# Layer-norm centering and scaling in the main pipeline moved from GpSimd to VectorE, with new entries in the stage schedule

A Trainium2 kernel in raw Bass, reviewed for correctness before it was run.

## The reference

~~~python
import numpy as np
import jax
import jax.numpy as jnp
def _softmax(x, axis=-1):
    return jax.nn.softmax(x, axis=axis)
def _gelu(x):
    return jax.nn.gelu(x, approximate=True)
def _silu(x):
    return jax.nn.silu(x)
def _sigmoid(x):
    return jax.nn.sigmoid(x)
def _layernorm(x, axis=-1, eps=1e-05):
    m = jnp.mean(x, axis=axis, keepdims=True)
    v = jnp.var(x, axis=axis, keepdims=True)
    return (x - m) / jnp.sqrt(v + eps)
def _scatter_add(tgt, idx, src, axis=0):
    return tgt.at[idx].add(src)
def _segment_sum(src, seg, n):
    return jax.ops.segment_sum(src, seg, n)
kernel_name = 'mk_adj_preln_d4_adj_r2_8bc050'
def setup_inputs(seed: int=0):
    np.random.seed(seed)
    _w = jnp.asarray
    def _rec_inputs():
        import jax
        import jax.numpy as jnp
        _gk = jax.random.key(seed)
        x = -0.0002928 + 1 * jax.random.normal(jax.random.fold_in(_gk, 1), (32, 256, 128), jnp.float32)
        _w = (1.0 + jnp.arange(256, dtype=jnp.float32)) ** (-0.5)
        _w = _w / _w.mean()
        _pij = jnp.clip(0.03125 * _w[:, None] * _w[None, :], 0.0, 1.0)
        _a = jax.random.uniform(jax.random.fold_in(_gk, 2), (32, 256, 256)) < _pij
        adj = _a.astype(jnp.int32)
        return (x, adj)
    x, adj = _rec_inputs()
    def _L0_gnn_setup():
        import jax, jax.numpy as jnp
        import numpy as np
        ALPHA = 0.2
        NEG_BIG = -9000000000000000.0
        key = jax.random.key(seed)
        k1, k2, k3, k4 = jax.random.split(key, 4)
        B, N, Fin, Fout = (8, 1024, 128, 128)
        h = jax.random.normal(k1, (B, N, Fin), dtype=jnp.float32)
        adj = jax.random.randint(k2, (B, N, N), 0, 2, dtype=jnp.int32)
        W = jax.random.normal(k3, (Fin, Fout), dtype=jnp.float32) * 0.05
        a = jax.random.normal(k4, (2 * Fout, 1), dtype=jnp.float32) * 0.05
        return {'h': h, 'adj': adj, 'W': W, 'a': a}
    _L0_gnn_all = _L0_gnn_setup()
    _L0_gnn_in = {k: v for k, v in _L0_gnn_all.items() if k in ('W', 'a')}
    del _L0_gnn_all
    def _L1_gnn_setup():
        import jax, jax.numpy as jnp
        import numpy as np
        NEG_INF = -9000000000000000.0
        LEAKY_SLOPE = 0.2
        key = jax.random.key(seed)
        k1, k2, k3, k4, k5, k6 = jax.random.split(key, 6)
        B, N, D = (256, 200, 128)
        hidden = jax.random.normal(k1, (B, N, D), dtype=jnp.float32)
        adj = jax.random.randint(k2, (B, N, N), 0, 5, dtype=jnp.int32)
        a0 = jax.random.normal(k3, (D,), dtype=jnp.float32)
        a1 = jax.random.normal(k4, (D,), dtype=jnp.float32)
        a2 = jax.random.normal(k5, (D,), dtype=jnp.float32)
        a3 = jax.random.normal(k6, (D,), dtype=jnp.float32)
        return {'hidden': hidden, 'adj': adj, 'a0': a0, 'a1': a1, 'a2': a2, 'a3': a3}
    _L1_gnn_all = _L1_gnn_setup()
    _L1_gnn_in = {k: v for k, v in _L1_gnn_all.items() if k in ('a0', 'a1', 'a2', 'a3')}
    del _L1_gnn_all
    def _L2_gnn_setup():
        import jax, jax.numpy as jnp
        import numpy as np
        B, N, D_IN, D_OUT, R = (8, 1024, 128, 128, 4)
        key = jax.random.key(seed)
        k1, k2, k3, k4 = jax.random.split(key, 4)
        x = jax.random.normal(k1, (B, N, D_IN), dtype=jnp.float32)
        adj = jnp.zeros((1,), dtype=jnp.float32)
        relation = jax.random.randint(k2, (B, N, N), 0, R + 1, dtype=jnp.int32)
        weight = jax.random.normal(k3, (R, D_IN, D_OUT), dtype=jnp.float32) * 0.05
        bias = jax.random.normal(k4, (D_OUT,), dtype=jnp.float32) * 0.05
        return {'x': x, 'adj': adj, 'relation': relation, 'weight': weight, 'bias': bias}
    _L2_gnn_all = _L2_gnn_setup()
    _L2_gnn_in = {k: v for k, v in _L2_gnn_all.items() if k in ('adj', 'weight', 'bias')}
    del _L2_gnn_all
    def _L3_gnn_setup():
        import jax, jax.numpy as jnp
        import numpy as np
        ALPHA = 0.2
        NEG_BIG = -9000000000000000.0
        key = jax.random.key(seed)
        k1, k2, k3, k4 = jax.random.split(key, 4)
        B, N, Fin, Fout = (16, 512, 128, 128)
        h = jax.random.normal(k1, (B, N, Fin), dtype=jnp.float32)
        adj = jax.random.randint(k2, (B, N, N), 0, 2, dtype=jnp.int32)
        def xavier(k, shape, gain=1.414):
            fan_in, fan_out = (shape[0], shape[1])
            bound = gain * np.sqrt(6.0 / (fan_in + fan_out))
            return jax.random.uniform(k, shape, jnp.float32, -bound, bound)
        W = xavier(k3, (Fin, Fout))
        a = xavier(k4, (2 * Fout, 1))
        return {'h': h, 'adj': adj, 'W': W, 'a': a}
    _L3_gnn_all = _L3_gnn_setup()
    _L3_gnn_in = {k: v for k, v in _L3_gnn_all.items() if k in ('W', 'a')}
    del _L3_gnn_all
    return {'x': x, 'adj': adj, 'L0_gnn_W': _L0_gnn_in['W'], 'L0_gnn_a': _L0_gnn_in['a'], 'L1_gnn_a0': _L1_gnn_in['a0'], 'L1_gnn_a1': _L1_gnn_in['a1'], 'L1_gnn_a2': _L1_gnn_in['a2'], 'L1_gnn_a3': _L1_gnn_in['a3'], 'L2_gnn_adj': _L2_gnn_in['adj'], 'L2_gnn_weight': _L2_gnn_in['weight'], 'L2_gnn_bias': _L2_gnn_in['bias'], 'L3_gnn_W': _L3_gnn_in['W'], 'L3_gnn_a': _L3_gnn_in['a']}
def reference(x, adj, L0_gnn_W, L0_gnn_a, L1_gnn_a0, L1_gnn_a1, L1_gnn_a2, L1_gnn_a3, L2_gnn_adj, L2_gnn_weight, L2_gnn_bias, L3_gnn_W, L3_gnn_a):
    import jax
    import jax.numpy as jnp
    def _L0_gnn_ref(h, adj, W, a):
        import jax, jax.numpy as jnp
        import numpy as np
        ALPHA = 0.2
        NEG_BIG = -9000000000000000.0
        Wh = jnp.einsum('bni,io->bno', h, W)
        Fout = W.shape[1]
        a1 = a[:Fout, 0]
        a2 = a[Fout:, 0]
        s1 = Wh @ a1
        s2 = Wh @ a2
        e = s1[:, :, None] + s2[:, None, :]
        e = jnp.where(e > 0, e, ALPHA * e)
        e = jnp.where(adj > 0, e, NEG_BIG)
        attention = jax.nn.softmax(e, axis=-1)
        h_prime = jnp.einsum('bij,bjo->bio', attention, Wh)
        return h_prime
    def _L1_gnn_ref(hidden, adj, a0, a1, a2, a3):
        import jax, jax.numpy as jnp
        import numpy as np
        NEG_INF = -9000000000000000.0
        LEAKY_SLOPE = 0.2
        def edge_score(a):
            s = jnp.einsum('bid,bjd->bij', hidden * a, hidden)
            return jax.nn.leaky_relu(s, LEAKY_SLOPE)
        e0, e1, e2, e3 = (edge_score(a0), edge_score(a1), edge_score(a2), edge_score(a3))
        alpha = jnp.where(adj == 1, e0, NEG_INF)
        alpha = jnp.where(adj == 2, e1, alpha)
        alpha = jnp.where(adj == 3, e2, alpha)
        alpha = jnp.where(adj == 4, e3, alpha)
        alpha = jax.nn.softmax(alpha, axis=-1)
        return jnp.matmul(alpha, hidden)
    def _L2_gnn_ref(x, adj, relation, weight, bias):
        import jax, jax.numpy as jnp
        import numpy as np
        B, N, D_IN, D_OUT, R = (8, 1024, 128, 128, 4)
        rel_ids = jnp.arange(1, weight.shape[0] + 1, dtype=relation.dtype)
        masks = (relation[None] == rel_ids[:, None, None, None]).astype(x.dtype)
        h = jnp.einsum('rbnm,bmd->rbnd', masks, x)
        y = jnp.einsum('rbnd,rdo->bno', h, weight)
        return y + bias
    def _L3_gnn_ref(h, adj, W, a):
        import jax, jax.numpy as jnp
        import numpy as np
        ALPHA = 0.2
        NEG_BIG = -9000000000000000.0
        Fout = W.shape[1]
        Wh = jnp.einsum('bnf,fo->bno', h, W)
        a1, a2 = (a[:Fout, 0], a[Fout:, 0])
        f1 = Wh @ a1
        f2 = Wh @ a2
        e = jax.nn.leaky_relu(f1[:, :, None] + f2[:, None, :], negative_slope=ALPHA)
        attention = jnp.where(adj > 0, e, jnp.float32(NEG_BIG))
        attention = jax.nn.softmax(attention, axis=2)
        h_prime = jnp.einsum('bij,bjo->bio', attention, Wh)
        return jax.nn.elu(h_prime)
    h = jnp.maximum(_layernorm(x, axis=-1), 0.0)
    x = x + _L0_gnn_ref(h, adj, L0_gnn_W, L0_gnn_a)
    h = jnp.maximum(_layernorm(x, axis=-1), 0.0)
    x = x + _L1_gnn_ref(h, adj, L1_gnn_a0, L1_gnn_a1, L1_gnn_a2, L1_gnn_a3)
    h = jnp.maximum(_layernorm(x, axis=-1), 0.0)
    x = x + _L2_gnn_ref(h, L2_gnn_adj, adj, L2_gnn_weight, L2_gnn_bias)
    h = jnp.maximum(_layernorm(x, axis=-1), 0.0)
    x = x + _L3_gnn_ref(h, adj, L3_gnn_W, L3_gnn_a)
    return x
_drawn_inputs = setup_inputs
def setup_inputs(seed=0):
    import zlib
    import numpy as np
    out = dict(_drawn_inputs(seed))
    spreads = {}
    factors = {'L0_gnn_a': 3.266, 'L2_gnn_bias': 3.512}
    for name, (base, spread) in spreads.items():
        noise = np.random.default_rng([zlib.crc32(name.encode()), seed]).standard_normal(out[name].shape)
        drawn = base * np.exp(spread * noise) if base else spread * noise
        out[name] = jnp.asarray(drawn.astype(out[name].dtype))
    for name, factor in factors.items():
        out[name] = (out[name] * factor).astype(out[name].dtype)
    return out
~~~

## The kernel before

This version passed the check below.

Parts that the change does not touch are left out, as marked.

~~~python
import itertools
import numpy as np
import concourse.bass as bass
from concourse import mybir
from contextlib import ExitStack
B, N, D = 32, 256, 128
P = 128
T = N // P
R = 4
EPS = 1e-5
SLOPE = 0.2
BIG = 2.0 ** 53
SLOTS = 8
ROUNDS = B // SLOTS
ALL, ATTEND, GATS, NORMED, MULTI_REL, RGCN_REL = (0, 1, 2, 3), (0, 1, 3), (0, 3), (1, 2), (1,), (2,)
NOT_LAST, NOT_MULTI, FIRST, LAST = (0, 1, 2), (0, 2, 3), (0,), (3,)
ORDER = [(layer, rnd * SLOTS + k) for rnd in range(ROUNDS) for layer in range(4) for k in range(SLOTS)]
UNIT = {unit: n for n, unit in enumerate(ORDER)}
COUNTS = {layers: list(itertools.accumulate(int(layer in layers) for layer, _ in ORDER))
          for layers in (ALL, ATTEND, GATS, NORMED, MULTI_REL, RGCN_REL, NOT_LAST, NOT_MULTI, FIRST, LAST)}
LAG_MAX = 9
def nth(layers, n):
    return COUNTS[layers][n]
def pipeline(stages):
    for s in range(len(ORDER) + LAG_MAX):
        for stage, lag, layers in stages:
            if 0 <= s - lag < len(ORDER) and ORDER[s - lag][0] in layers:
                stage(s - lag, *ORDER[s - lag])
GAT = ["stats", "aggr", "eps", "rstd", "norm", "xT", "hT", "wh", "v", "z", "relu", "e", "exp",
       "pT", "pTs", "pv", "rinv", "res"]
MULTI = (["stats", "aggr", "eps", "rstd", "norm", "h", "xT", "hT", "fill"]
         + [s + str(r) for r in range(R) for s in ("haT", "s", "pick")]
         + ["relu", "e", "exp", "pT", "pTs", "pv", "rinv", "res"])
RGCN = (["stats", "aggr", "eps", "rstd", "norm", "h"]
        + [s + str(r) for r in range(R) for s in ("m", "mh", "mhT")] + ["y", "xb", "res"])
STEPS = (["none", "rel", "relT", "masks"] + ["0" + s for s in GAT] + ["1" + s for s in MULTI]
         + ["2" + s for s in RGCN] + ["3" + s for s in GAT]
         + ["3ye", "3m", "3w", "3out"])
AT = {s: i + 1 for i, s in enumerate(STEPS)}
def gat_stack(nc, x, adj, w0, a0, m0, m1, m2, m3, w2, b2, w3, a3, out):
    f32, bf16, i32, u32 = mybir.dt.float32, mybir.dt.bfloat16, mybir.dt.int32, mybir.dt.uint32
    ALU = mybir.AluOpType
    ACT = mybir.ActivationFunctionType
# ... lines 44 to 47 left out
    with ctx:
        def sb(name, shape, dt=f32):
            return ctx.enter_context(nc.sbuf_tensor(name, shape, dt))
        def sem(name):
            return ctx.enter_context(nc.semaphore(name))
# ... lines 53 to 61 left out
        ones = sb("ones", [P, 1])
        xin = sb("xin", [P, SLOTS, T, D])
        x1 = sb("x1", [P, SLOTS, T, D])
        edges = sb("edges", [P, SLOTS, T, N], i32)
        absent = sb("absent", [P, SLOTS, T, N], bf16)
# ... lines 67 to 69 left out
        st = sb("st", [P, SLOTS, T, 6])
        mv = sb("mv", [P, SLOTS, T, 2])
        ve = sb("ve", [P, SLOTS, T])
        rs = sb("rs", [P, SLOTS, T])
        nb = sb("nb", [P, SLOTS, T])
        neg_max0 = sb("neg_max0", [P, B, T])
# ... lines 76 to 120 left out
        gout = sb("gout", [P, T, D])
        bank = [ctx.enter_context(nc.psum_tensor(f"bank{i}", [P, 512], f32)) for i in range(8)]
        ps_x = bank[0][:, 0:N]
        ps_v = bank[1][:, 0:T * (D + 2)].rearrange("p (t c) -> p t c", t=T)
        ps_z = bank[2][:, :].rearrange("p (t n) -> p t n", t=T)
        ps_p = bank[3][:, :].rearrange("p (t n) -> p t n", t=T)
        ps_o = bank[4][:, 0:T * D].rearrange("p (t d) -> p t d", t=T)
        ps_w = bank[6][:, :]
        ps_rel = bank[5][:, 0:N].bitcast(bf16).rearrange("p (t n) -> p t n", t=T)
        def bank_x(n):
            return bank[0][:, 0:N]
        def bank_v(n):
            return bank[1][:, 0:T * (D + 2)].rearrange("p (t c) -> p t c", t=T)
        def bank_edgesT(n):
            return bank[1][:, 0:N].bitcast(bf16).rearrange("p (t n) -> p t n", t=T)
        def bank_z(n):
            return bank[2 + n % 2][:, :].rearrange("p (t n) -> p t n", t=T)
        def bank_p(n):
            return bank[4 + n % 2][:, :].rearrange("p (t n) -> p t n", t=T)
        def bank_o(n):
            return bank[6 + n % 2][:, 0:T * (1 + D)].rearrange("p (t c) -> p t c", t=T)
        def row_max(layer, g, t):
            return neg_max0[:, g, t:t + 1] if layer == 0 else neg_max[:, g % SLOTS, t:t + 1]
        x_loaded = [sem(f"x_loaded{k}") for k in range(SLOTS)]
        edges_loaded = [sem(f"edges_loaded{k}") for k in range(SLOTS)]
        stored = [sem(f"stored{k}") for k in range(SLOTS)]
        absent_ready = sem("absent_ready")
        stats_ready = sem("stats_ready")
        mv_ready = sem("mv_ready")
        ve_ready = sem("ve_ready")
        rs_ready = sem("rs_ready")
        nb_ready = sem("nb_ready")
        less_mean = sem("less_mean")
        centered = sem("centered")
        rectified = sem("rectified")
        h_ready = sem("h_ready")
        hT_put = sem("hT_put")
        hT_ready = sem("hT_ready")
        haT_ready = sem("haT_ready")
        v_put = sem("v_put")
        v_ready = sem("v_ready")
        z_put = sem("z_put")
        r_ready = sem("r_ready")
        z_taken = sem("z_taken")
        p_ready = sem("p_ready")
        pT_put = sem("pT_put")
        pT_ready = sem("pT_ready")
        o_put = sem("o_put")
        rinv_ready = sem("rinv_ready")
        expy_ready = sem("expy_ready")
        elu_ready = sem("elu_ready")
        expm_ready = sem("expm_ready")
        o_taken = sem("o_taken")
        xb_ready = sem("xb_ready")
        result_ready = sem("result_ready")
        sp_passed = sem("sp_passed")
        flag_step = sem("flag_step")
        flag_ready = sem("flag_ready")
        gat_loaded = sem("gat_loaded")
        loaded = sem("loaded")
        ident_ready = sem("ident_ready")
        wT_done = sem("wT_done")
        wT_ready = sem("wT_ready")
        wa_done = sem("wa_done")
        constants = sem("constants")
# ... lines 186 to 190 left out
        G = len(STEPS)
        GAT_WEIGHTS = 6 * 16
        WEIGHTS = (R + 2) * 16
        block = ctx.enter_context(nc.Block())
        @block.sync
        def _(sp):
            for k in range(SLOTS):
                sp.dma_start(xin[:, k].rearrange("p t d -> p (t d)"), x_v[k]).then_inc(x_loaded[k], 16)
                if k == 0:
                    for i, (w, a) in enumerate(((w0, a0), (w3, a3))):
# ... lines 201 to 207 left out
            sp.dma_start(w_rel[:, :, :], w2.rearrange("r i o -> i r o")).then_inc(loaded, 16)
            sp.dma_start(bias[:, :], b2.rearrange("(o d) -> o d", o=1).to_broadcast([P, D])).then_inc(loaded, 16)
            def load(g):
                k = g % SLOTS
                sp.wait_ge(o_taken, nth(ALL, UNIT[0, g - SLOTS]))
                sp.dma_start(xin[:, k].rearrange("p t d -> p (t d)"), x_v[g]).then_inc(x_loaded[k], 16)
                sp.wait_ge(absent_ready, nth(FIRST, UNIT[0, g - SLOTS]))
                sp.dma_start(edges[:, k].rearrange("p t n -> p (t n)"), adj_v[g]).then_inc(edges_loaded[k], 16)
            def store(g):
                k = g % SLOTS
                sp.wait_ge(result_ready, nth(LAST, UNIT[3, g]))
                sp.dma_start(out_v[g], result[:, k].rearrange("p t d -> p (t d)")).then_inc(stored[k], 16)
            for rnd in range(ROUNDS):
# ... lines 221 to 225 left out
            for k in range(SLOTS):
                sp.wait_ge(stored[k], 16 * ROUNDS)
            sp.wait_ge(flag_ready, 1)
            with sp.If(sp.value_load(flag[0:1, 0:1], min_val=0, max_val=P) > 0):
                sp.sem_inc(g_step, 1)
                sp.sem_inc(g_stored, 16)
                with sp.Fori(0, B) as g:
                    sp.wait_ge(g_step, g * G + 1)
                    sp.dma_start(gx[:, :, :].rearrange("p t d -> p (t d)"), x_v[bass.ds(g, 1), :, :].rearrange("o p n -> (o p) n")).then_inc(g_loaded, 16)
                    sp.dma_start(gadj[:, :, :].rearrange("p t n -> p (t n)"), adj_v[bass.ds(g, 1), :, :].rearrange("o p n -> (o p) n")).then_inc(g_loaded, 16)
                    sp.wait_ge(g_step, g * G + G + 1)
                    sp.dma_start(out_v[bass.ds(g, 1), :, :].rearrange("o p n -> (o p) n"), gout[:, :, :].rearrange("p t d -> p (t d)")).then_inc(g_stored, 16)
                sp.wait_ge(g_stored, 16 * B + 16)
        @block.gpsimd
        def _(pool):
            pool.memset(ident[:, :], 0.0).then_inc(ident_ready, 1)
            pool.memset(ident_bf[:, :], 0.0).then_inc(ident_ready, 1)
            pool.wait_ge(ident_ready, 2)
            for m in (ident, ident_bf):
                pool.affine_select(out=m[:, :], in_=m[:, :], compare_op=ALU.not_equal, fill=1.0, base=0,
                                   pattern=[[-1, P]], channel_multiplier=1).then_inc(ident_ready, 1)
            pool.memset(minus_half[:, :], -0.5).then_inc(ident_ready, 1)
            pool.memset(ones[:, :], 1.0).then_inc(ident_ready, 1)
            pool.memset(h[:, :, :, 0:1], 1.0).then_inc(ident_ready, 1)
            pool.memset(val[:, :, :, 0:1], 1.0).then_inc(ident_ready, 1)
            pool.wait_ge(ident_ready, 8)
            def inverse_deviation(n, layer, g):
                k = g % SLOTS
                if ORDER[n] == (1, 0):
                    pool.wait_ge(loaded, WEIGHTS)
                pool.wait_ge(ve_ready, nth(ALL, n))
                pool.tensor_tensor(rs[:, k], ve[:, k], minus_half[:, :], ALU.pow).then_inc(rs_ready, 1)
            def center(n, layer, g):
                k = g % SLOTS
                pool.wait_ge(rs_ready, nth(ALL, n))
                pool.tensor_tensor(h[:, k, :, 1:], (xin if layer == 0 else x1)[:, k],
                                   mv[:, k, :, 0:1].to_broadcast([P, T, D]), ALU.subtract).then_inc(less_mean, 1)
                pool.wait_ge(less_mean, nth(ATTEND, n))
                pool.tensor_tensor(h[:, k, :, 1:], h[:, k, :, 1:],
                                   rs[:, k, :].rearrange("p (t o) -> p t o", o=1).to_broadcast([P, T, D]),
                                   ALU.mult).then_inc(centered, 1)
            def add_bias(n, layer, g):
                k = g % SLOTS
                pool.wait_ge(o_taken, nth(ALL, UNIT[1, g]))
                pool.tensor_tensor(xb[:, k], x1[:, k],
                                   bias[:, :].rearrange("p (o d) -> p o d", o=1).to_broadcast([P, T, D]),
                                   ALU.add).then_inc(xb_ready, 1)
            def add_x(n, layer, g):
                k = g % SLOTS
                pool.wait_ge(elu_ready, nth(LAST, UNIT[3, g]))
                pool.tensor_tensor(result[:, k], result[:, k], x1[:, k], ALU.add).then_inc(result_ready, 1)
            pipeline([(center, 1, MULTI_REL), (inverse_deviation, 0, RGCN_REL), (center, 1, GATS),
                            (add_bias, 0, RGCN_REL), (inverse_deviation, 0, ATTEND), (add_x, 8, LAST)])
            pool.wait_ge(flag_ready, 1)
            with pool.If(pool.value_load(flag[0:1, 0:1], min_val=0, max_val=P) > 0):
                with pool.Fori(0, B) as g:
                    for layer in range(4):
                        pool.wait_ge(g_step, g * G + AT[f"{layer}eps"])
                        pool.sem_inc(pool_passed, 1)
                        pool.tensor_scalar(gve[:, :], gmv[:, :, 1], EPS, None, ALU.add).then_inc(g_step, 1)
                        pool.wait_ge(g_step, g * G + AT[f"{layer}rstd"])
                        pool.tensor_tensor(grs[:, :], gve[:, :], minus_half[:, :], ALU.pow).then_inc(g_step, 1)
        @block.scalar
        def _(act):
            def turn(g, name):
                act.wait_ge(g_step, g * G + AT[name])
            def softmax_steps(g, layer, s1):
                turn(g, f"{layer}relu")
                for t in range(T):
                    src = ps_z[:, t, :] if s1 else gz[:, t, :]
                    last = act.activation(gr[:, t, :], src, ACT.Relu,
                                          bias=gv[:, t, D:D + 1] if s1 else 0.0, scale=(1 - SLOPE) / SLOPE)
                last.then_inc(g_step, 1)
                turn(g, f"{layer}exp")
                for t in range(T):
                    last = act.activation(gp[:, t, :], ge[:, t, :], ACT.Exp, bias=gnm[:, t:t + 1], scale=-1.0,
                                          accum_out=gsum[:, t:t + 1])
                last.then_inc(g_step, 1)
                turn(g, f"{layer}pTs")
                act.activation(gpT[:, :, :], ps_p, ACT.Copy).then_inc(g_step, 1)
            act.wait_ge(ident_ready, 8)
            act.wait_ge(wT_done, 2)
            for i in range(2):
                last = act.activation(w_gatT[i][:, :], ps_w[:, i * D:(i + 1) * D], ACT.Copy)
# ... lines 310 to 315 left out
            def normalize(n, layer, g):
                k = g % SLOTS
                act.wait_ge(nb_ready, nth(RGCN_REL, n))
                for t in range(T):
                    last = act.activation(h[:, k, t, 1:], x1[:, k, t], ACT.Relu, bias=nb[:, k, t:t + 1],
                                          scale=rs[:, k, t:t + 1])
                last.then_inc(h_ready, 1)
            def take_hT(n, layer, g):
                k = g % SLOTS
                act.wait_ge(hT_put, nth(ATTEND, n))
                act.activation(hT[:, n % 4], bank_x(n), ACT.Relu).then_inc(hT_ready, 1)
            def take_v(n, layer, g):
                k = g % SLOTS
                act.wait_ge(v_put, nth(NOT_MULTI, n))
                if layer == 2:
                    act.activation(edgesT[:, n % 2], bank_edgesT(n), ACT.Copy, bias=1.0,
                                   scale=1.0 / BIG).then_inc(v_ready, 1)
                else:
                    act.activation(val[:, k, :, 1:], bank_v(n), ACT.Copy).then_inc(v_ready, 1)
            def upper_part(n, layer, g):
                k = g % SLOTS
                act.wait_ge(z_put, nth(ALL, n))
                if layer == 1:
                    act.activation(upper[:, n % 4], bank_z(n), ACT.Relu, scale=(1 - SLOPE) / SLOPE).then_inc(r_ready, 1)
                else:
                    for t in range(T):
                        last = act.activation(upper[:, n % 4, t], bank_z(n)[:, t], ACT.Relu,
                                              bias=val[:, k, t, D + 1:D + 2], scale=(1 - SLOPE) / SLOPE)
                    last.then_inc(r_ready, 1)
            def exponentials(n, layer, g):
                k = g % SLOTS
                act.wait_ge(z_taken, nth(ALL, n))
                for t in range(T):
                    last = act.activation(prob[:, n % 4, t], neg_s[:, n % 4, t], ACT.Exp, bias=row_max(layer, g, t),
                                          scale=-1.0)
                last.then_inc(p_ready, 1)
            def take_pT(n, layer, g):
                k = g % SLOTS
                act.wait_ge(pT_put, nth(ATTEND, n))
                act.activation(pT[:, n % 4], bank_p(n), ACT.Copy).then_inc(pT_ready, 1)
            def elu_exponential(n, layer, g):
                k = g % SLOTS
                act.wait_ge(o_taken, nth(ALL, n))
                act.activation(expy[:, n % 4], y[:, n % 4], ACT.Exp).then_inc(expy_ready, 1)
            pipeline([(take_v, 3, RGCN_REL), (elu_exponential, 8, LAST),
                           (take_hT, 3, FIRST), (normalize, 2, RGCN_REL), (take_hT, 3, MULTI_REL), (take_pT, 6, GATS),
                           (exponentials, 5, LAST), (take_pT, 6, MULTI_REL), (exponentials, 5, FIRST),
                           (upper_part, 4, GATS), (exponentials, 5, MULTI_REL), (upper_part, 4, MULTI_REL),
                           (take_v, 3, GATS)])
            act.wait_ge(flag_ready, 1)
            with act.If(act.value_load(flag[0:1, 0:1], min_val=0, max_val=P) > 0):
                with act.Fori(0, B) as g:
                    for layer in range(4):
# ... lines 369 to 374 left out
                        elif layer == 1:
                            turn(g, "1hT")
                            act.activation(ghT[:, :], ps_x, ACT.Relu).then_inc(g_step, 1)
                            softmax_steps(g, layer, False)
                        else:
                            for r in range(R):
                                turn(g, f"2mhT{r}")
# ... lines 382 to 385 left out
        def _(dve):
# ... lines 387 to 391 left out
                for t in range(T):
                    last = dve.tensor_tensor_reduce(out=ge[:, t, :], in0=z[:, t, :], in1=gr[:, t, :],
                                                    scale=-1.0, scalar=3.0e38, op0=ALU.add, op1=ALU.min,
                                                    accum_out=gnm[:, t:t + 1])
                last.then_inc(g_step, 1)
                turn(g, f"{layer}rinv")
                dve.reciprocal(grinv[:, :], gsum[:, :]).then_inc(g_step, 1)
            def statistics(n, layer, g):
                k = g % SLOTS
                if layer == 0:
                    dve.wait_ge(x_loaded[k], 16 * (g // SLOTS) + 16)
                else:
                    dve.wait_ge(o_taken, nth(ALL, UNIT[layer - 1, g]))
                src = xin if layer == 0 else x1
                for t in range(T):
                    last = dve.bn_stats(st[:, k, t], src[:, k, t])
                last.then_inc(stats_ready, 1)
            def mean_and_variance(n, layer, g):
                k = g % SLOTS
                dve.wait_ge(stats_ready, nth(ALL, n))
                dve.sem_inc(dve_passed, 1)
                for t in range(T):
                    last = dve.bn_aggr(mv[:, k, t], st[:, k, t])
                last.then_inc(mv_ready, 1)
            def take_hT(n, layer, g):
                k = g % SLOTS
                dve.wait_ge(hT_put, nth(ATTEND, n))
                dve.tensor_scalar(hT[:, n % 4], bank_x(n), 0.0, None, ALU.max).then_inc(hT_ready, 1)
            def add_eps(n, layer, g):
                k = g % SLOTS
                dve.wait_ge(mv_ready, nth(ALL, n))
                dve.tensor_scalar(ve[:, k], mv[:, k, :, 1], EPS, None, ALU.add).then_inc(ve_ready, 1)
            def rectify(n, layer, g):
                k = g % SLOTS
                dve.wait_ge(centered, nth(ATTEND, n))
                dve.tensor_scalar(h[:, k, :, 1:], h[:, k, :, 1:], 0.0, None, ALU.max).then_inc(rectified, 1)
            def minus_mean(n, layer, g):
                k = g % SLOTS
                dve.wait_ge(rs_ready, nth(ALL, n))
                dve.scalar_tensor_tensor(nb[:, k], mv[:, k, :, 0], -1.0, rs[:, k], ALU.mult,
                                         ALU.mult).then_inc(nb_ready, 1)
            def mask_edges(n, layer, g):
                k = g % SLOTS
                dve.wait_ge(edges_loaded[k], 16 * (g // SLOTS) + 16)
                if g >= SLOTS:
                    dve.wait_ge(z_put, nth(ALL, UNIT[3, g - SLOTS]))
                for t in range(T):
                    last = dve.tensor_scalar(absent[:, k, t].rearrange("p (u q) -> p u q", u=T),
                                             edges[:, k, t].bitcast(u32).rearrange("p (q u) -> p u q", u=T),
                                             -1.0, BIG, ALU.add, ALU.mult)
                last.then_inc(absent_ready, 1)
            def scale_hT(n, layer, g):
                k = g % SLOTS
                dve.wait_ge(hT_ready, nth(ATTEND, n))
                if ORDER[n] == (1, 0):
                    dve.wait_ge(loaded, WEIGHTS)
                dve.tensor_scalar(haT[:, n % 4], hT[:, n % 4], a_rel[:, 0:1], SLOPE, ALU.mult,
                                  ALU.mult).then_inc(haT_ready, 1)
            def take_z(n, layer, g):
                k = g % SLOTS
                if layer == 2:
                    dve.wait_ge(z_put, nth(ALL, n))
                    dve.tensor_copy(mhT[:, n % 4], bank_z(n)[:, 0]).then_inc(z_taken, 1)
                    return
                dve.wait_ge(r_ready, nth(ATTEND, n))
                dve.sem_inc(dve_passed, 1)
                for t in range(T):
# ... lines 459 to 462 left out
            def invert_sums(n, layer, g):
                k = g % SLOTS
                dve.wait_ge(o_put, nth(ALL, n))
                dve.reciprocal(rinv[:, k], bank_o(n)[:, :, 0]).then_inc(rinv_ready, 1)
            def residual(n, layer, g):
                k = g % SLOTS
                if layer == 2:
                    dve.wait_ge(xb_ready, nth(RGCN_REL, UNIT[2, g]))
                    dve.wait_ge(o_put, nth(ALL, n))
                    dve.tensor_tensor(x1[:, k], bank_o(n)[:, :, 1:], xb[:, k], ALU.add).then_inc(o_taken, 1)
                    return
                dve.wait_ge(rinv_ready, nth(ATTEND, n))
                src = xin if layer == 0 else x1
                for t in range(T):
                    last = dve.scalar_tensor_tensor(x1[:, k, t], bank_o(n)[:, t, 1:], rinv[:, k, t:t + 1],
                                                    src[:, k, t], ALU.mult, ALU.add)
                last.then_inc(o_taken, 1)
            def elu_lower(n, layer, g):
                k = g % SLOTS
                dve.wait_ge(expy_ready, nth(LAST, UNIT[3, g]))
                dve.tensor_scalar(expy[:, n % 4], expy[:, n % 4], 1.0, -1.0, ALU.min, ALU.add).then_inc(expm_ready, 1)
            def divide(n, layer, g):
                k = g % SLOTS
                dve.wait_ge(rinv_ready, nth(ATTEND, n))
                dve.tensor_tensor(y[:, n % 4], bank_o(n)[:, :, 1:],
                                  rinv[:, k, :].rearrange("p (t o) -> p t o", o=1).to_broadcast([P, T, D]),
                                  ALU.mult).then_inc(o_taken, 1)
            def elu(n, layer, g):
                k = g % SLOTS
                dve.wait_ge(expm_ready, nth(LAST, UNIT[3, g]))
                if g >= SLOTS:
                    dve.wait_ge(stored[k], 16 * (g // SLOTS))
                dve.tensor_tensor(result[:, k], expy[:, n % 4], y[:, n % 4], ALU.max).then_inc(elu_ready, 1)
            pipeline([(add_eps, 1, MULTI_REL), (elu_lower, 9, LAST), (statistics, 0, MULTI_REL),
                           (add_eps, 1, FIRST), (divide, 8, LAST), (mask_edges, 4, FIRST), (add_eps, 1, LAST),
                           (statistics, 0, FIRST), (elu, 9, LAST), (minus_mean, 2, RGCN_REL), (take_z, 5, LAST),
                           (statistics, 0, RGCN_REL), (take_z, 5, MULTI_REL), (add_eps, 1, RGCN_REL),
                           (take_hT, 3, LAST), (statistics, 0, LAST), (invert_sums, 7, FIRST), (take_z, 5, (0, 2)),
                           (invert_sums, 7, LAST), (mean_and_variance, 0, LAST), (residual, 7, FIRST),
                           (mean_and_variance, 0, RGCN_REL), (residual, 7, RGCN_REL),
                           (mean_and_variance, 0, MULTI_REL), (invert_sums, 7, MULTI_REL), (scale_hT, 3, MULTI_REL),
                           (residual, 7, MULTI_REL), (rectify, 1, MULTI_REL), (mean_and_variance, 0, FIRST)])
            dve.wait_ge(z_taken, len(ORDER))
            dve.tensor_scalar(other[:, :], neg_max0[:, :, :].rearrange("p b t -> p (b t)"), -0.5 * BIG, None,
                              ALU.is_lt).then_inc(flag_step, 1)
            dve.wait_ge(flag_step, 1)
            dve.reduce_max(other_row[:, :], other[:, :], mybir.AxisListType.X).then_inc(flag_step, 1)
            dve.wait_ge(flag_step, 3)
            dve.tensor_copy(flag[:, :], bank[0][0:1, 0:1]).then_inc(flag_ready, 1)
            dve.wait_ge(flag_ready, 1)
            with dve.If(dve.value_load(flag[0:1, 0:1], min_val=0, max_val=P) > 0):
                with dve.Fori(0, B) as g:
                    dve.wait_ge(g_loaded, 32 * g + 32)
                    adj_t = gadj[:, :, :].rearrange("p t (q u) -> p t u q", u=T)
                    def cols(a, t):
                        return a[:, t, :].rearrange("p (u q) -> p u q", u=T)
                    for t in range(T):
                        last = dve.tensor_scalar(cols(gabsent, t), adj_t[:, t], 0.0, -BIG, ALU.is_le, ALU.mult)
                    last.then_inc(g_step, 1)
                    for t in range(T):
                        last = dve.tensor_scalar(cols(grel, t), adj_t[:, t], 0.0, float(R + 1), ALU.max, ALU.min)
                    last.then_inc(g_step, 1)
                    turn(g, "masks")
                    for r in range(R):
                        for t in range(T):
                            dve.tensor_scalar(cols(gis[:, r], t), adj_t[:, t], float(r + 1), None, ALU.is_equal)
                    dve.tensor_copy(grelT[:, :, :], ps_rel).then_inc(g_step, 1)
                    for layer in range(4):
                        turn(g, f"{layer}stats")
                        for t in range(T):
                            last = dve.bn_stats(gst[:, t, :], gx[:, t, :])
                        last.then_inc(g_step, 1)
                        turn(g, f"{layer}aggr")
                        dve.sem_inc(dve_passed, 1)
# ... lines 537 to 540 left out
                        for t in range(T):
                            last = dve.tensor_scalar(gxn[:, t, :], gx[:, t, :], gmv[:, t, 0:1], grs[:, t:t + 1],
                                                     ALU.subtract, ALU.mult)
                        last.then_inc(g_step, 1)
                        if layer in NORMED:
                            turn(g, f"{layer}h")
                            dve.tensor_scalar(gh[:, :, :], gxn[:, :, :], 0.0, None, ALU.max).then_inc(g_step, 1)
                        if layer == 1:
                            turn(g, "1fill")
                            dve.memset(gz[:, :, :], -BIG).then_inc(g_step, 1)
                            for r in range(R):
                                turn(g, f"1haT{r}")
                                dve.tensor_scalar(ghaT[:, :], ghT[:, :], a_rel[:, r:r + 1], SLOPE, ALU.mult,
                                                  ALU.mult).then_inc(g_step, 1)
                                turn(g, f"1pick{r}")
                                dve.sem_inc(dve_passed, 1)
                                dve.copy_predicated(gz[:, :, :], gis[:, r], ps_z).then_inc(g_step, 1)
                        if layer == 2:
# ... lines 559 to 567 left out
                            dve.tensor_tensor(gx[:, :, :], ps_o, gxb[:, :, :], ALU.add).then_inc(g_step, 1)
                        else:
                            softmax_steps(g, layer, gz if layer == 1 else ps_z)
                            if layer == 3:
                                break
                            turn(g, f"{layer}res")
                            for t in range(T):
                                last = dve.scalar_tensor_tensor(gx[:, t, :], ps_o[:, t, :], grinv[:, t:t + 1],
                                                                gx[:, t, :], ALU.mult, ALU.add)
                            last.then_inc(g_step, 1)
                    turn(g, "3res")
                    for t in range(T):
                        last = dve.tensor_scalar(gy[:, t, :], ps_o[:, t, :], grinv[:, t:t + 1], None, ALU.mult)
                    last.then_inc(g_step, 1)
                    turn(g, "3m")
# ... lines 583 to 589 left out
        def _(pe):
# ... lines 591 to 601 left out
            def put_hT(n, layer, g):
                k = g % SLOTS
                if nth(ATTEND, n) > 1:
                    pe.wait_ge(hT_ready, nth(ATTEND, n) - 1)
                if layer == 1:
                    pe.wait_ge(rectified, nth(MULTI_REL, n))
                else:
                    pe.wait_ge(centered, nth(ATTEND, n))
                for t in range(T):
                    last = pe.transpose(bank_x(n)[:, t * P:(t + 1) * P], h[:, k, t, 1:], ident[:, :])
                last.then_inc(hT_put, 1)
            def put_v(n, layer, g):
# ... lines 614 to 616 left out
                if layer == 2:
                    for t in range(T):
                        for u in range(T):
                            last = pe.transpose(bank_edgesT(n)[:, u, t * P:(t + 1) * P],
                                                absent[:, k, t, u * P:(u + 1) * P], ident_bf[:, :])
                else:
                    pe.wait_ge(hT_ready, nth(ATTEND, n))
                    for t in range(T):
                        last = pe.matmul(bank_v(n)[:, t], hT[:, n % 4, t * P:(t + 1) * P], w_gat[layer // 3][:, :],
                                         start=True, stop=True)
                last.then_inc(v_put, 1)
            def put_z(n, layer, g):
                k = g % SLOTS
                if n >= 2:
                    pe.wait_ge(z_taken, nth(ALL, n) - 2)
                z = bank_z(n)
                if layer == 2:
                    pe.wait_ge(h_ready, nth(RGCN_REL, n))
                    pe.wait_ge(v_ready, nth(NOT_MULTI, n))
                    for u in range(T):
# ... lines 637 to 639 left out
                if layer == 0:
                    pe.wait_ge(absent_ready, nth(FIRST, UNIT[0, g]))
                if ORDER[n] == (1, 0):
                    pe.wait_ge(loaded, WEIGHTS)
                if layer == 1:
                    pe.wait_ge(haT_ready, nth(MULTI_REL, UNIT[1, g]))
                else:
                    pe.wait_ge(v_ready, nth(NOT_MULTI, n))
                for t in range(T):
                    if layer == 1:
                        pe.matmul(z[:, t], haT[:, n % 4, t * P:(t + 1) * P], hT[:, n % 4], start=True, stop=False,
                                  skip_group_check=True)
                    else:
                        for u in range(T):
                            pe.matmul(z[:, t, u * P:(u + 1) * P], val[:, k, u, D + 2:D + 3].to_broadcast([P, P]),
                                      ident[:, :], start=(u == 0), stop=False, is_transpose=True,
                                      skip_group_check=True)
# ... lines 657 to 659 left out
            def put_pT(n, layer, g):
                k = g % SLOTS
                if nth(ATTEND, n) > 2:
                    pe.wait_ge(pT_ready, nth(ATTEND, n) - 2)
                pe.wait_ge(p_ready, nth(ATTEND, n))
                for t in range(T):
                    for u in range(T):
# ... lines 667 to 669 left out
            def put_o(n, layer, g):
                k = g % SLOTS
                if n >= 2:
                    pe.wait_ge(o_taken, nth(ALL, n) - 2)
                if layer == 2:
                    pe.wait_ge(z_taken, nth(ALL, n))
                    for t in range(T):
                        last = pe.matmul(bank_o(n)[:, t, 1:], mhT[:, n % 4, t * P:(t + 1) * P], w_rel[:, 0],
                                         start=True, stop=True)
                else:
                    pe.wait_ge(pT_ready, nth(ATTEND, n))
                    values = h[:, k] if layer == 1 else val[:, k, :, 0:1 + D]
                    for t in range(T):
                        for u in range(T):
                            last = pe.matmul(bank_o(n)[:, t], pT[:, n % 4, u, t * P:(t + 1) * P], values[:, u],
                                             start=(u == 0), stop=(u == T - 1))
                last.then_inc(o_put, 1)
            pipeline([(put_pT, 6, LAST), (put_o, 7, GATS), (put_z, 4, LAST), (put_o, 7, RGCN_REL),
                          (put_v, 3, (2, 3)), (put_pT, 6, FIRST), (put_z, 4, RGCN_REL), (put_hT, 2, LAST),
                          (put_z, 4, FIRST), (put_v, 3, FIRST), (put_o, 7, MULTI_REL), (put_pT, 6, MULTI_REL),
                          (put_z, 4, MULTI_REL), (put_hT, 2, (0, 1))])
            pe.wait_ge(flag_step, 2)
            pe.matmul(bank[0][0:1, 0:1], other_row[:, :], ones[:, :], start=True, stop=True).then_inc(flag_step, 1)
# ... lines 693 to 710 left out
            with pe.If(pe.value_load(flag[0:1, 0:1], min_val=0, max_val=P) > 0):
                with pe.Fori(0, B) as g:
# ... lines 713 to 718 left out
                    for layer in range(4):
                        if layer in (0, 3):
# ... lines 721 to 727 left out
                            for t in range(T):
                                for u in range(T):
                                    pe.matmul(ps_z[:, t, u * P:(u + 1) * P],
                                              gv[:, u, D + 1:D + 2].to_broadcast([P, P]), ident[:, :],
                                              start=(u == 0), stop=False, is_transpose=True, skip_group_check=True)
                                last = pe.matmul(ps_z[:, t, :], ident_bf[:, :], gabsent[:, t, :], start=False,
# ... lines 734 to 736 left out
                        elif layer == 1:
# ... lines 738 to 744 left out
                            attend(g, layer, gh)
                        else:
                            for r in range(R):
                                turn(g, f"2mh{r}")
# ... lines 749 to 758 left out
_INS = ["x", "adj", "L0_gnn_W", "L0_gnn_a", "L1_gnn_a0", "L1_gnn_a1", "L1_gnn_a2", "L1_gnn_a3",
        "L2_gnn_weight", "L2_gnn_bias", "L3_gnn_W", "L3_gnn_a"]
def kernel(**inputs):
# ... lines 762 to 765 left out
    for name in _INS:
        a = np.ascontiguousarray(inputs[name])
        arrays[f"in_{name}"] = a
        args.append(nc.dram_tensor(f"in_{name}", a.shape, mybir.dt.from_np(a.dtype), kind="ExternalInput").ap())
    args.append(nc.dram_tensor("out_x", (B, N, D), mybir.dt.float32, kind="ExternalOutput").ap())
# ... lines 771 to 774 left out
~~~

## The change

The change takes the two GpSimd passes that compute `(x - mean) * rstd` for the attention layers and replaces them with one fused VectorE `tensor_scalar` per row tile, using the mean and inverse deviation as per-partition scalars. This removes a broadcast-operand pass and the `less_mean` handshake, and leaves GpSimd with the power, the bias add and the final residual. The new `center` stage keeps lag 1 and still signals `centered`, so the consumers on TensorE and VectorE stay as they were.

~~~diff
--- before.py
+++ after.py
@@ -149,9 +149,8 @@
         mv_ready = sem("mv_ready")
         ve_ready = sem("ve_ready")
         rs_ready = sem("rs_ready")
         nb_ready = sem("nb_ready")
-        less_mean = sem("less_mean")
         centered = sem("centered")
         rectified = sem("rectified")
         h_ready = sem("h_ready")
         hT_put = sem("hT_put")
@@ -254,17 +253,8 @@
                 if ORDER[n] == (1, 0):
                     pool.wait_ge(loaded, WEIGHTS)
                 pool.wait_ge(ve_ready, nth(ALL, n))
                 pool.tensor_tensor(rs[:, k], ve[:, k], minus_half[:, :], ALU.pow).then_inc(rs_ready, 1)
-            def center(n, layer, g):
-                k = g % SLOTS
-                pool.wait_ge(rs_ready, nth(ALL, n))
-                pool.tensor_tensor(h[:, k, :, 1:], (xin if layer == 0 else x1)[:, k],
-                                   mv[:, k, :, 0:1].to_broadcast([P, T, D]), ALU.subtract).then_inc(less_mean, 1)
-                pool.wait_ge(less_mean, nth(ATTEND, n))
-                pool.tensor_tensor(h[:, k, :, 1:], h[:, k, :, 1:],
-                                   rs[:, k, :].rearrange("p (t o) -> p t o", o=1).to_broadcast([P, T, D]),
-                                   ALU.mult).then_inc(centered, 1)
             def add_bias(n, layer, g):
                 k = g % SLOTS
                 pool.wait_ge(o_taken, nth(ALL, UNIT[1, g]))
                 pool.tensor_tensor(xb[:, k], x1[:, k],
@@ -273,9 +263,9 @@
             def add_x(n, layer, g):
                 k = g % SLOTS
                 pool.wait_ge(elu_ready, nth(LAST, UNIT[3, g]))
                 pool.tensor_tensor(result[:, k], result[:, k], x1[:, k], ALU.add).then_inc(result_ready, 1)
-            pipeline([(center, 1, MULTI_REL), (inverse_deviation, 0, RGCN_REL), (center, 1, GATS),
+            pipeline([(inverse_deviation, 0, RGCN_REL),
                             (add_bias, 0, RGCN_REL), (inverse_deviation, 0, ATTEND), (add_x, 8, LAST)])
             pool.wait_ge(flag_ready, 1)
             with pool.If(pool.value_load(flag[0:1, 0:1], min_val=0, max_val=P) > 0):
                 with pool.Fori(0, B) as g:
@@ -420,8 +410,15 @@
             def add_eps(n, layer, g):
                 k = g % SLOTS
                 dve.wait_ge(mv_ready, nth(ALL, n))
                 dve.tensor_scalar(ve[:, k], mv[:, k, :, 1], EPS, None, ALU.add).then_inc(ve_ready, 1)
+            def center(n, layer, g):
+                k = g % SLOTS
+                dve.wait_ge(rs_ready, nth(ALL, n))
+                for t in range(T):
+                    last = dve.tensor_scalar(h[:, k, t, 1:], (xin if layer == 0 else x1)[:, k, t],
+                                             mv[:, k, t, 0:1], rs[:, k, t:t + 1], ALU.subtract, ALU.mult)
+                last.then_inc(centered, 1)
             def rectify(n, layer, g):
                 k = g % SLOTS
                 dve.wait_ge(centered, nth(ATTEND, n))
                 dve.tensor_scalar(h[:, k, :, 1:], h[:, k, :, 1:], 0.0, None, ALU.max).then_inc(rectified, 1)
@@ -493,16 +490,16 @@
                 if g >= SLOTS:
                     dve.wait_ge(stored[k], 16 * (g // SLOTS))
                 dve.tensor_tensor(result[:, k], expy[:, n % 4], y[:, n % 4], ALU.max).then_inc(elu_ready, 1)
             pipeline([(add_eps, 1, MULTI_REL), (elu_lower, 9, LAST), (statistics, 0, MULTI_REL),
-                           (add_eps, 1, FIRST), (divide, 8, LAST), (mask_edges, 4, FIRST), (add_eps, 1, LAST),
+                           (add_eps, 1, FIRST), (center, 1, GATS), (divide, 8, LAST), (mask_edges, 4, FIRST), (add_eps, 1, LAST),
                            (statistics, 0, FIRST), (elu, 9, LAST), (minus_mean, 2, RGCN_REL), (take_z, 5, LAST),
                            (statistics, 0, RGCN_REL), (take_z, 5, MULTI_REL), (add_eps, 1, RGCN_REL),
                            (take_hT, 3, LAST), (statistics, 0, LAST), (invert_sums, 7, FIRST), (take_z, 5, (0, 2)),
                            (invert_sums, 7, LAST), (mean_and_variance, 0, LAST), (residual, 7, FIRST),
                            (mean_and_variance, 0, RGCN_REL), (residual, 7, RGCN_REL),
                            (mean_and_variance, 0, MULTI_REL), (invert_sums, 7, MULTI_REL), (scale_hT, 3, MULTI_REL),
-                           (residual, 7, MULTI_REL), (rectify, 1, MULTI_REL), (mean_and_variance, 0, FIRST)])
+                           (residual, 7, MULTI_REL), (center, 1, MULTI_REL), (rectify, 1, MULTI_REL), (mean_and_variance, 0, FIRST)])
             dve.wait_ge(z_taken, len(ORDER))
             dve.tensor_scalar(other[:, :], neg_max0[:, :, :].rearrange("p b t -> p (b t)"), -0.5 * BIG, None,
                               ALU.is_lt).then_inc(flag_step, 1)
             dve.wait_ge(flag_step, 1)
~~~

## The check

The check is the build for the chip, then a run in the instruction-level simulator with its race detector on. The run must end, and the outputs must be finite and agree with the reference within bounds. The ways it can end:

A. it passes
B. a data race: two accesses to the same memory (SBUF, PSUM or DRAM) that nothing orders, a PSUM bank conflict among them
C. a semaphore race: a wait that different increments can meet, or an increment or clear that is not ordered with a wait and can change what the wait sees
D. deadlock or hang: instructions wait on each other for ever, whether the build finds the cycle, the simulator stops, or the run times out
E. NaN or inf turns up in an output or on the way
F. wrong values: finite, but they differ from the reference by more than the check allows
G. a read of memory that was never written or still holds another tile's data, or an access out of bounds
H. the build refuses the kernel: no space, an operand or instruction that the hardware rules do not allow, or a check of the builder such as low-precision accumulation
I. the chip stops the program with an error

## The review, before the run

**Schedule order on VectorE (highest risk).** `center` used to run on GpSimd, one step after `inverse_deviation`. It now sits in the same in-order queue as `add_eps`, which starts the chain it waits on:

- `add_eps(n)` on VectorE increments `ve_ready`.
- `inverse_deviation(n)` on GpSimd waits `pool.wait_ge(ve_ready, nth(ALL, n))` and increments `rs_ready`.
- `center(n)` on VectorE waits `dve.wait_ge(rs_ready, nth(ALL, n))`.

Both VectorE stages have lag 1, so they handle the same unit in the same step. Only list order decides which comes first, so each layer needs its own check.

- Layer 1: `(add_eps, 1, MULTI_REL)` is first in the list. `(center, 1, MULTI_REL)` is near the end, just before `rectify`. Safe.
- Layer 0: `(add_eps, 1, FIRST), (center, 1, GATS)` are adjacent and in the right order. VectorE stalls for the GpSimd power but progresses.
- Layer 3: `GATS` is `(0, 3)`, so the same `center` entry also serves layer 3. The layer-3 entry `(add_eps, 1, LAST)` comes later, after `divide` and `mask_edges`. Here `center(n)` is issued before `add_eps(n)`.

**Working it out.** `ORDER` puts layers 0, 1 and 2 of round 0 at n = 0..23, so layer 3 starts at n = 24 and its lag-1 stages run at step 25. By the end of step 24, `add_eps` has run for n = 0..23. `ve_ready` is therefore 24, and `rs_ready` can reach at most 24.

At step 25 the entries `add_eps` for MULTI_REL and FIRST do not match unit 24. `elu_lower` and `statistics` for MULTI_REL do not match either. The first stage that runs is `center(24)`, which waits for `rs_ready >= nth(ALL, 24) = 25`.

GpSimd is at `inverse_deviation(24)`, waiting for `ve_ready >= 25`. That increment belongs to `add_eps(24)`, which lies behind the blocked `center(24)` on VectorE. In the code shown, no other instruction increments either semaphore, and each is incremented once per unit. The cycle cannot be broken. TensorE, ScalarE and SP then run out of satisfiable waits, and `store(0)` is never reached.

**Could something fail earlier, in units 0 to 23?**

- `mv`: written by `bn_aggr`. VectorE waits on `mv_ready` in `add_eps(n)` before `center(n)` for layers 0 and 1. Ordered.
- `rs`: the read is covered by `rs_ready`. Its rewrite for the slot's next layer is eight units later, behind `ve_ready` and the whole attention chain of the earlier unit. Ordered.
- `h`: layer 1 overwrites a slot that `put_hT` read in layer 0. `invert_sums` on VectorE waited on `o_put`, which TensorE signals after that transpose. Column 0 holds the ones and is not touched by `[..., 1:]`.
- `x1` and `xin`: `statistics` waits on `o_taken` or `x_loaded` before `center` reads. The `xin` reload waits on a later `o_taken`.
- `centered`: one increment per attention unit, in unit order, on `last`. `nth(ATTEND, n)` still matches in `put_hT` and `rectify`.
- GpSimd backlog: `add_x(n-9)` precedes `inverse_deviation(n)`. It needs `elu(n-9)` at VectorE step n, one step before `center(n)`. No cycle there.
- Removing `less_mean`: its only shown uses were in the deleted function.

**Operands and numerics.** The form `tensor_scalar(..., subtract, mult)` with two `[P, 1]` scalars already appears in the fallback for `gxn`. `mv` and `rs` take the default f32, so they satisfy the Trainium skill's VectorE page, which requires two pointer scalars to share a dtype. The result is the same centering and scaling as before. No PSUM bank is touched.

**Least trusted place:** the single `(center, 1, GATS)` entry placed between `(add_eps, 1, FIRST)` and `(add_eps, 1, LAST)`.

Chances: A 2%, B 1%, C 1%, D 94%, E 0.5%, F 0.5%, G 0.5%, H 0.5%, I 0%.

Forecast: D.

## The result

The version deadlocked.

~~~text
DeadlockException: Deadlock detected!
simulate(): machine quiescent with 36 timeline(s) still parked — deadlock:
  core 0 I-113: parked on SemWait { wait: SyncWait { sync_type: semaphore, id: 151, ant_name: Some("result_ready"), wait_mode: sem_ge_imm, wait_value: Some(1), wait_reg: None }, receive_overhead_ns: 0 }
  core 0 I-2583: parked on SemWait { wait: SyncWait { sync_type: semaphore, id: 128, ant_name: Some("rs_ready"), wait_mode: sem_ge_imm, wait_value: Some(25), wait_reg: None }, receive_overhead_ns: 7 }
  core 0 I-2584: parked on DeviceAcquire { device: Engine { engine: DVE, component: WAIT_STAGE }, role: OTHER, parts: DeviceParts { mask: 65535, mode: 0 } }
  core 0 I-2586: parked on DeviceAcquire { device: Engine { engine: DVE, component: WAIT_STAGE }, role: OTHER, parts: DeviceParts { mask: 65535, mode: 0 } }
  core 0 I-2588: parked on DeviceAcquire { device: Engine { engine: DVE, component: WAIT_STAGE }, role: OTHER, parts: DeviceParts { mask: 65535, mode: 0 } }
  core 0 I-2590: parked on DeviceAcquire { device: Engine { engine: DVE, component: WAIT_STAGE }, role: OTHER, parts: DeviceParts { mask: 65535, mode: 0 } }
  core 0 I-2591: parked on DeviceAcquire { device: Engine { engine: DVE, component: WAIT_STAGE }, role: OTHER, parts: DeviceParts { mask: 65535, mode: 0 } }
  core 0 I-2593: parked on DeviceAcquire { device: Engine { engine: DVE, component: WAIT_STAGE }, role: OTHER, parts: DeviceParts { mask: 65535, mode: 0 } }
  core 0 I-2595: parked on DeviceAcquire { device: Engine { engine: DVE, component: WAIT_STAGE }, role: OTHER, parts: DeviceParts { mask: 65535, mode: 0 } }
  core 0 I-372: parked on SemWait { wait: SyncWait { sync_type: semaphore, id: 127, ant_name: Some("ve_ready"), wait_mode: sem_ge_imm, wait_value: Some(25), wait_reg: None }, receive_overhead_ns: 35 }
  core 0 I-374: parked on DeviceAcquire { device: Engine { engine: Pool, component: WAIT_STAGE }, role: OTHER, parts: DeviceParts { mask: 65535, mode: 0 } }
  core 0 I-376: parked on DeviceAcquire { device: Engine { engine: Pool, component: WAIT_STAGE }, role: OTHER, parts: DeviceParts { mask: 65535, mode: 0 } }
  core 0 I-378: parked on DeviceAcquire { device: Engine { engine: Pool, component: WAIT_STAGE }, role: OTHER, parts: DeviceParts { mask: 65535, mode: 0 } }
  core 0 I-380: parked on DeviceAcquire { device: Engine { engine: Pool, component: WAIT_STAGE }, role: OTHER, parts: DeviceParts { mask: 65535, mode: 0 } }
  core 0 I-382: parked on DeviceAcquire { device: Engine { engine: Pool, component: WAIT_STAGE }, role: OTHER, parts: DeviceParts { mask: 65535, mode: 0 } }
[cut]
~~~

## The repair

A later version passed the same check. Against the failing version:

~~~diff
--- before.py
+++ after.py
@@ -485,23 +485,23 @@
                                   rinv[:, k, :].rearrange("p (t o) -> p t o", o=1).to_broadcast([P, T, D]),
                                   ALU.mult).then_inc(o_taken, 1)
             def elu(n, layer, g):
                 k = g % SLOTS
                 dve.wait_ge(expm_ready, nth(LAST, UNIT[3, g]))
                 if g >= SLOTS:
                     dve.wait_ge(stored[k], 16 * (g // SLOTS))
                 dve.tensor_tensor(result[:, k], expy[:, n % 4], y[:, n % 4], ALU.max).then_inc(elu_ready, 1)
             pipeline([(add_eps, 1, MULTI_REL), (elu_lower, 9, LAST), (statistics, 0, MULTI_REL),
-                           (add_eps, 1, FIRST), (center, 1, GATS), (divide, 8, LAST), (mask_edges, 4, FIRST), (add_eps, 1, LAST),
+                           (add_eps, 1, FIRST), (divide, 8, LAST), (mask_edges, 4, FIRST), (add_eps, 1, LAST),
                            (statistics, 0, FIRST), (elu, 9, LAST), (minus_mean, 2, RGCN_REL), (take_z, 5, LAST),
                            (statistics, 0, RGCN_REL), (take_z, 5, MULTI_REL), (add_eps, 1, RGCN_REL),
                            (take_hT, 3, LAST), (statistics, 0, LAST), (invert_sums, 7, FIRST), (take_z, 5, (0, 2)),
-                           (invert_sums, 7, LAST), (mean_and_variance, 0, LAST), (residual, 7, FIRST),
+                           (center, 1, GATS), (invert_sums, 7, LAST), (mean_and_variance, 0, LAST), (residual, 7, FIRST),
                            (mean_and_variance, 0, RGCN_REL), (residual, 7, RGCN_REL),
                            (mean_and_variance, 0, MULTI_REL), (invert_sums, 7, MULTI_REL), (scale_hT, 3, MULTI_REL),
                            (residual, 7, MULTI_REL), (center, 1, MULTI_REL), (rectify, 1, MULTI_REL), (mean_and_variance, 0, FIRST)])
             dve.wait_ge(z_taken, len(ORDER))
             dve.tensor_scalar(other[:, :], neg_max0[:, :, :].rearrange("p b t -> p (b t)"), -0.5 * BIG, None,
                               ALU.is_lt).then_inc(flag_step, 1)
             dve.wait_ge(flag_step, 1)
             dve.reduce_max(other_row[:, :], other[:, :], mybir.AxisListType.X).then_inc(flag_step, 1)
             dve.wait_ge(flag_step, 3)
~~~

## Which parts matter

Each of these was run through the same check:

- only the part of the repair at lines 494 to 494 (from `(add_eps, 1, FIRST), (center, 1, GATS), (divide, 8, LAST), (mask_edges`) of the failing version: deadlocked, as before
- only the part of the repair at lines 498 to 498 (from `(invert_sums, 7, LAST), (mean_and_variance, 0, LAST), (residual, 7, FI`) of the failing version: failed with a data race ("RaceCondition: Single-core race (core 0) / WRITE(h) without proper synchronization with prior op WRITE(h) which is DVE instruction #6, but this WRITE is only synchronized with DVE instructions through #5. / Prior Instruction I-2092 : DVE TensorScalarPtr wait:S[rs_ready]>=1 out=[dt.float32@h_set+1:[[2064, 128], [1, 128]]] in=[dt.float32@xin_set:[[2048, 128], [1, 128]], dt.float32@mv_set:[[32, 128], [1, 1]], dt.float32@rs_set:[[16, 128], [1, 1]]] op0=AluOpType.subtract reverse0=False op1=AluOpType.mult reverse1=False apply_transpose=False is_tensor_scalar_")

## Why

**The lines.** The new VectorE entry is placed as `(add_eps, 1, FIRST), (center, 1, GATS), (divide, 8, LAST), (mask_edges, 4, FIRST), (add_eps, 1, LAST)`. `GATS` is `(0, 3)`, so this one entry serves layers 0 and 3. `add_eps` has a separate entry for each layer. Both stages have lag 1, so within a step only list order decides which comes first on VectorE. For layer 0, `add_eps` precedes `center`. For layer 3, `center` precedes `add_eps`.

**Code order, then the waits.** With eight slots, round 0 of `ORDER` gives layers 0, 1 and 2 the units 0 to 23, and unit 24 is the first of layer 3. Its lag-1 stages belong to step 25. In that step VectorE's program has `center(24)` first and `add_eps(24)` later.

- `center(24)` waits `dve.wait_ge(rs_ready, nth(ALL, n))`, and `nth(ALL, 24)` is 25.
- The 25th `rs_ready` comes from `inverse_deviation(24)` on GpSimd, which waits for `ve_ready` at 25.
- The 25th `ve_ready` comes from `add_eps(24)`, which stands behind the blocked `center(24)`.

`add_eps(24)` was not short of its own input, because `mean_and_variance(24)` has lag 0 and lies in step 24.

**The tool's message.** I-2583 is parked on `rs_ready` with `wait_value: Some(25)`. The other VectorE stage shown that waits on `rs_ready`, `minus_mean`, serves only layer 2, whose units never need the value 25. The waiter is therefore `center(24)`. I-372 is parked on `ve_ready` at 25, which is `inverse_deviation(24)`. I-113 waits for `result_ready` at 1, which is the wait in `store(0)`, since `nth(LAST, 24)` is 1. The entries on DVE and Pool `WAIT_STAGE` are instructions queued behind the blocked ones.

**The repair.** It is a single move: `(center, 1, GATS)` leaves line 494 and reappears on line 498, after `(take_z, 5, (0, 2))`. It now follows `add_eps` for both layers it serves. Every wait stays in place and the cycle goes, so this is a cure. The repair contains no unrelated lines.

**The partial runs.**

- Line 494 alone deletes the entry, and that run deadlocked too. By the code the reason is different: no layer-0 unit increments `centered`, and the first layer-1 `center`, in step 9 on VectorE, lies behind `take_z(0)` in step 5, which itself depends on `put_hT(0)`. So `put_hT(0)` can never pass its wait. That run's message is not shown.
- Line 498 alone leaves two `(center, 1, GATS)` entries. It failed with a race between two VectorE writes of `h`. The prior one, I-2092, waits for `rs_ready` at 1 and reads `xin`, which fits `center(0)`. The second write of the same rows has no wait on the first. This came before layer 3, so the run says nothing about the original cycle; by the code, the early entry would still block there.

Both halves of the move are needed.

**Not settled.** The evidence does not show that the entry must sit as late as line 498. By the same argument, placing it directly after `(add_eps, 1, LAST)` should also remove the cycle (not run).

## On a chip

A chip would very likely hang here too. The code makes the waits unsatisfiable, and the Trainium skill's TensorE page says that VectorE and GpSimd queues are strict FIFO, so `add_eps(24)` could not overtake `center(24)`; its page on debugging hangs lists unsatisfiable semaphore waits as a cause and describes the execute timing out. No chip run is shown.

## The review in hindsight

The review was right on both the letter and the mechanism. The deciding step was to check the order of `add_eps` and `center` separately for each layer that the `GATS` entry covers: "Here `center(n)` is issued before `add_eps(n)`." It then counted to unit 24, step 25 and the value 25, and the tool reports that value, 25, in the waits on `rs_ready` and `ve_ready`.

There is one small error. The review says "`store(0)` is never reached". The dump shows I-113 parked on `result_ready` at 1, which is the first wait of `store(0)`. SP did reach it; what never happened was the increment, and so the DMA behind the wait. This does not affect the forecast.

Its reading of units 0 to 23 as safe fits the run, which got as far as waits for 25 on both semaphores.

## What to carry to other kernels

When a stage moves to another engine's in-order queue, list the stages there that feed it, even through a third engine, and check that each feeder is issued first. Where one schedule entry serves several layers and its feeder has an entry per layer, make the check for each layer, because the first can be right while a later one deadlocks. Moving an entry means a deletion and an insertion together: here the deletion alone deadlocked, and the insertion alone ran the stage twice and raced.
